# A change to a kernel

A Trainium2 kernel in Tile for eight cores. Each change is traced through the code before it is run; then its result is given, and at the end why.

## The inputs

From the reference program:

~~~python
kernel_name = 'mk_seq_preln_d1_jaxref_r8_30cbd6'
_drawn_inputs = setup_float32
def setup_float32(seed: int=0):
    np.random.seed(seed)
    _w = jnp.asarray
    def _L0_attn_setup():
        import jax, jax.numpy as jnp
        import numpy as np
        DIM = 128
        B, N = (8, 512)
        EPS = 1e-06
        key = jax.random.key(0)
        k1, k2, k3, k4 = jax.random.split(key, 4)
        x = jax.random.normal(k1, (B, N, DIM), dtype=jnp.float32)
        s = 1.0 / np.sqrt(DIM)
        W_qkv = jax.random.uniform(k2, (3 * DIM, DIM), jnp.float32, -s, s)
        W_out = jax.random.uniform(k3, (DIM, DIM), jnp.float32, -s, s)
        b_out = jax.random.uniform(k4, (DIM,), jnp.float32, -s, s)
        return {'x': x, 'W_qkv': W_qkv, 'W_out': W_out, 'b_out': b_out}
    _L0_attn_in = _L0_attn_setup()
    def _L0_ffn_setup():
        import math
        import jax, jax.numpy as jnp
        from jax import lax
        import numpy as np
        E = 16
        K = 2
        CF = 1.25
        key = jax.random.key(0)
        k0, k1, k2, k3, k4 = jax.random.split(key, 5)
        B, S, D, H = (2, 256, 128, 128)
        scale = 0.02
        return {'x': jax.random.normal(k0, (B, S, D), dtype=jnp.float32), 'router_w': jax.random.normal(k1, (D, E), dtype=jnp.float32) * scale, 'gate_w': jax.random.normal(k2, (E, D, H), dtype=jnp.float32) * scale, 'up_w': jax.random.normal(k3, (E, D, H), dtype=jnp.float32) * scale, 'down_w': jax.random.normal(k4, (E, H, D), dtype=jnp.float32) * scale}
    _L0_ffn_in = _L0_ffn_setup()
    _d = {'L0_attn_x': _L0_attn_in['x'], 'L0_attn_W_qkv': _L0_attn_in['W_qkv'], 'L0_attn_W_out': _L0_attn_in['W_out'], 'L0_attn_b_out': _L0_attn_in['b_out'], 'L0_ffn_router_w': _L0_ffn_in['router_w'], 'L0_ffn_gate_w': _L0_ffn_in['gate_w'], 'L0_ffn_up_w': _L0_ffn_in['up_w'], 'L0_ffn_down_w': _L0_ffn_in['down_w']}
    _x0 = _d['L0_attn_x']
    _d['L0_attn_x'] = jax.random.normal(jax.random.fold_in(jax.random.key(0), 1), (16, 256, 128), dtype=_x0.dtype)
    del _x0
    return _d
def setup_float32(seed=0):
    import zlib
    import numpy as np
    out = dict(_drawn_inputs(seed))
    spreads = {}
    factors = {'L0_ffn_router_w': 8.0, 'L0_ffn_gate_w': 8.0, 'L0_ffn_up_w': 8.0, 'L0_ffn_down_w': 8.0}
    for name, (base, spread) in spreads.items():
        noise = np.random.default_rng([zlib.crc32(name.encode()), seed]).standard_normal(out[name].shape)
        drawn = base * np.exp(spread * noise) if base else spread * noise
        out[name] = jnp.asarray(drawn.astype(out[name].dtype))
    for name, factor in factors.items():
        out[name] = (out[name] * factor).astype(out[name].dtype)
    return out
def setup_inputs():
    return {k: jnp.asarray(v).astype(jnp.bfloat16) for k, v in setup_float32(0).items()}
~~~

## The kernel

This version passes the check below.

~~~python
import itertools
import struct
import concourse.bass as bass
import concourse.tile as tile
from concourse import mybir
from concourse.libnrt import CoreAddress, get_dma_mask_from_physical
from concourse.replica_groups import logical_to_physical_core_id
F32 = mybir.dt.float32
BF16 = mybir.dt.bfloat16
AF = mybir.ActivationFunctionType
OP = mybir.AluOpType
AX = mybir.AxisListType
ET = mybir.EngineType
D = 128
E = 16
CAP = 640.0
OUT = 2
EPS_HI = struct.unpack("<f", struct.pack("<I", struct.unpack("<I", struct.pack("<f", 1e-6))[0] & 0xFFFF0000))[0]
ALL = ("core_a", "core_b", "hbm")
def input_shard_spec():
    return {"L0_attn_x": (ALL, None, None)}
def kernel(tc: tile.TileContext, ins: dict, outs: list) -> None:
    nc = tc.nc
    x_d = ins["L0_attn_x"]
    wqkv_d = ins["L0_attn_W_qkv"]
    wout_d = ins["L0_attn_W_out"]
    bout_d = ins["L0_attn_b_out"]
    rw_d = ins["L0_ffn_router_w"]
    gw_d = ins["L0_ffn_gate_w"]
    uw_d = ins["L0_ffn_up_w"]
    dw_d = ins["L0_ffn_down_w"]
    out = outs[0]
    V, S, G, T = nc.vector, nc.scalar, nc.gpsimd, nc.tensor
    with (
        tc.sbuf_pool(name="const", bufs=1) as cp,
        tc.sbuf_pool(name="work", bufs=1) as wp,
        tc.sbuf_pool(name="moe", bufs=3) as mp,
        tc.psum_pool(name="psR", bufs=1) as pr_,
        tc.psum_pool(name="psA", bufs=1, reuse_waits="tile") as pa,
        tc.manual_schedule(engines={ET.PE, ET.Activation, ET.DVE, ET.Pool, ET.SP}),
    ):
        x_sb = wp.tile([128, 2, 2, D], BF16, name="x_sb")
        nc.sync.dma_start(
            out=x_sb[:].rearrange("p b j d -> p b (j d)"),
            in_=x_d[:, :, :].rearrange("b (p j) d -> p b (j d)", j=2),
        )
        wout = cp.tile([128, D], BF16, name="wout")
        S.dma_start(out=wout[:], in_=wout_d[:, :])
        wqkv = cp.tile([128, 3, D], BF16, name="wqkv")
        nc.sync.dma_start(out=wqkv[:], in_=wqkv_d[:, :].rearrange("(c e) d -> e c d", c=3))
        bout = cp.tile([128, D], BF16, name="bout")
        nc.sync.dma_start(out=bout[:], in_=bout_d[:].partition_broadcast(128))
        rw = cp.tile([128, E], BF16, name="rw")
        nc.sync.dma_start(out=rw[:], in_=rw_d[:, :])
        gw = cp.tile([128, E, D], BF16, name="gw")
        uw = cp.tile([128, E, D], BF16, name="uw")
        dw = cp.tile([128, E, D], BF16, name="dw")
        for h in range(2):
            s = slice(8 * h, 8 * h + 8)
            nc.sync.dma_start(out=gw[:, s, :], in_=gw_d[s, :, :].rearrange("e d h -> d e h"))
            nc.sync.dma_start(out=uw[:, s, :], in_=uw_d[s, :, :].rearrange("e d h -> d e h"))
        nc.sync.dma_start(out=dw[:], in_=dw_d[:, :, :].rearrange("e d h -> d e h"))
        S.preload_act_table(AF.Sqrt)
        idb = cp.tile([128, 128], BF16, name="idb")
        eps1 = cp.tile([128, 1], F32, name="eps1")
        ones = cp.tile([128, 128], BF16, name="ones")
        mean_w = cp.tile([128, 128], BF16, name="mean_w")
        tri = cp.tile([128, 2, 128], BF16, name="tri")
        sel = cp.tile([8, 8], BF16, name="sel")
        vo = wp.tile([128, 4, 130], BF16, name="vo")
        V.memset(eps1[:], 1e-5)
        onef = cp.tile([1, 128], F32, name="onef")
        V.memset(onef[:], 1.0)
        eps6 = cp.tile([1, 2], BF16, name="eps6")
        V.memset(eps6[:, 0:1], EPS_HI)
        V.memset(eps6[:, 1:2], 1e-6 - EPS_HI)
        V.memset(ones[:], 1.0)
        V.memset(tri[:], 1.0)
        V.memset(mean_w[:], 1.0 / D)
        V.memset(sel[:], 1.0)
        V.memset(vo[:, :, 128:129], 1.0)
        G.affine_select(
            out=idb[:], in_=ones[:], pattern=[[1, 128]], base=0, channel_multiplier=-1,
            compare_op=OP.is_equal, fill=0.0,
        )
        x4 = x_sb[:].rearrange("p b j d -> p (b j) d")
        def bank(tag, shape, dt, name):
            return pa.tile(shape, dt, name=name, tag=tag)
        warm = pa.tile([128, 128], F32, name="warm", tag="W")
        def spin(n):
            for _ in range(n):
                T.matmul(warm[:], lhsT=ones[:], rhs=ones[:], start=True, stop=True)
        spin(24)
        def ln_sqrt(mv, rs, b):
            S.activation(out=rs[:, 2 * b:2 * b + 2, :], in_=mv[:, :, 1:2], func=AF.Sqrt, bias=eps1[:])
        def ln_apply(mv, rs, src, dst, b):
            V.reciprocal(out=rs[:, 2 * b:2 * b + 2, :], in_=rs[:, 2 * b:2 * b + 2, :])
            for j in range(2):
                t = 2 * b + j
                V.tensor_scalar(
                    out=dst[:, t, :], in0=src[:, t, :], scalar1=mv[:, j, 0:1], scalar2=rs[:, t, :],
                    op0=OP.subtract, op1=OP.mult,
                )
        B2 = range(2)
        rs1 = wp.tile([128, 4, 1], F32, name="rs1")
        xn = wp.tile([128, 4, D], BF16, name="xn")
        xnT = wp.tile([128, 4, 128], BF16, name="xnT")
        k_sb = wp.tile([128, 4, 128], BF16, name="k_sb")
        qT = wp.tile([128, 512], BF16, name="qT")
        kvw = wp.tile([128, 2, 130], BF16, name="kvw")
        wT_ps = pr_.tile([128, 3, 128], BF16, name="wT_ps", tag="rA")
        wT = cp.tile([128, 4, 128], BF16, name="wT")
        wvo_ps = pa.tile([128, 128], F32, name="wvo_ps", tag="V0")
        def bn(src, st, b):
            for j in range(2):
                V.bn_stats(out=st[:, j, :], in_=src[:, 2 * b + j, :])
        def aggr(st, mv):
            for j in range(2):
                V.bn_aggr(out=mv[:, j, :], in_=st[:, j, :])
        st1 = [wp.tile([128, 2, 6], F32, name=f"st1{b}") for b in B2]
        mv1 = [wp.tile([128, 2, 2], F32, name=f"mv1{b}") for b in B2]
        bn(x4, st1[0], 0)
        aggr(st1[0], mv1[0])
        bn(x4, st1[1], 1)
        T.transpose(wT_ps[:, 2, :], wout[:], idb[:])
        T.transpose(wT_ps[:, 0, :], wqkv[:, 0, :], idb[:])
        T.transpose(wT_ps[:, 1, :], wqkv[:, 1, :], idb[:])
        spin(4)
        ln_sqrt(mv1[0], rs1, 0)
        S.copy(out=wT[:, 3, :], in_=wT_ps[:, 2, :])
        S.copy(out=wT[:, 0:2, :], in_=wT_ps[:, 0:2, :])
        ln_apply(mv1[0], rs1, x4, xn, 0)
        aggr(st1[1], mv1[1])
        T.matmul(wvo_ps[:], lhsT=wqkv[:, 2, :], rhs=wT[:, 3, :], start=True, stop=True)
        ln_sqrt(mv1[1], rs1, 1)
        idf = cp.tile([128, 128], F32, name="idf")
        G.tensor_copy(out=idf[:], in_=idb[:])
        rwf = cp.tile([128, E], F32, name="rwf")
        G.tensor_copy(out=rwf[:], in_=rw[:])
        xb = wp.tile([128, 4, D], F32, name="xb")
        for b in B2:
            G.tensor_tensor(
                out=xb[:, 2 * b:2 * b + 2, :], in0=x4[:, 2 * b:2 * b + 2, :],
                in1=bout[:].unsqueeze(1).broadcast_to([128, 2, D]), op=OP.add,
            )
        for i in range(2):
            G.affine_select(
                out=tri[:, i, :], in_=tri[:, i, :], pattern=[[1, 128]], base=0, channel_multiplier=-1,
                compare_op=OP.is_gt if i == 0 else OP.is_ge, fill=0.0,
            )
        strict, incl = tri[:, 0, :], tri[:, 1, :]
        pid = nc.sync.partition_id()
        G.affine_select(
            out=sel[:], in_=sel[:], pattern=[[1, 8]], base=0, channel_multiplier=-1, compare_op=OP.is_gt, fill=0.0
        )
        selc = cp.tile([8, 1], BF16, name="selc")
        nc.sync.dma_start(out=selc[:], in_=sel[:, bass.ds(pid, 1)])
        pert = cp.tile([1, 4, E], F32, name="pert")
        G.iota(pert[:], pattern=[[0, 4], [1, E]], base=0, channel_multiplier=0, allow_small_or_imprecise_dtypes=True)
        G.tensor_scalar(out=pert[:], in0=pert[:], scalar1=-2.0e-6, scalar2=0.0, op0=OP.mult, op1=OP.add)
        every = [wp.tile([128, 8, 2, D], BF16, name=f"every{b}") for b in B2]
        cm_ps = pr_.tile([128, E], F32, name="cm_ps", tag="rA")
        rwc = cp.tile([128, E], F32, name="rwc")
        v_ps, num_ps, xnT_ps = [], [], []
        def xn_transpose(b):
            xnT_ps.append(bank(f"X{b}", [128, 2, 128], BF16, f"xnT_ps{b}"))
            for j in range(2):
                T.transpose(xnT_ps[b][:, j, :], xn[:, 2 * b + j, :], idb[:])
        k_ps, q_ps = [], []
        def keys(b):
            k_ps.append(bank(f"V{b}", [128, 2, 128], F32, f"k_ps{b}"))
            for j in range(2):
                T.matmul(k_ps[b][:, j, :], lhsT=xnT[:, 2 * b + j, :], rhs=wT[:, 1, :], start=True, stop=True)
        def relu_k(b):
            V.tensor_scalar(
                out=k_sb[:, 2 * b:2 * b + 2, :], in0=k_ps[b][:], scalar1=0.0, scalar2=1e-6, op0=OP.max, op1=OP.add
            )
        def values(b):
            v_ps.append(bank(f"X{b}", [128, 2, 128], F32, f"v_ps{b}"))
            for j in range(2):
                T.matmul(v_ps[b][:, j, :], lhsT=xnT[:, 2 * b + j, :], rhs=wT[:, 2, :], start=True, stop=True)
        def queries(b):
            q_ps.append(bank(f"Q{b}", [128, 256], F32, f"q_ps{b}"))
            T.matmul(
                q_ps[b][:], lhsT=wT[:, 0, :], rhs=xnT[:, 2 * b:2 * b + 2, :].rearrange("p t c -> p (t c)"),
                start=True, stop=True,
            )
        def v_evac(b):
            S.copy(out=vo[:, 2 * b:2 * b + 2, 0:128], in_=v_ps[b][:])
        def key_value(b):
            kvw_ps = bank(f"V{b}", [128, 129], F32, f"kvw_ps{b}")
            for j in range(2):
                T.matmul(kvw_ps[:], lhsT=k_sb[:, 2 * b + j, :], rhs=vo[:, 2 * b + j, 0:129], start=(j == 0), stop=(j == 1))
            S.copy(out=kvw[:, b, 0:129], in_=kvw_ps[:])
        def den_eps(b):
            n = bank(f"Q{b}", [128, 2, 256], F32, f"num_ps{b}")
            num_ps.append(n)
            for j in range(2):
                for i in range(2):
                    T.matmul(
                        n[:, j, 128:129], lhsT=ones[0:1, :], rhs=eps6[:, i:i + 1],
                        start=(i == 0 and j == 0), stop=False, skip_group_check=True,
                    )
        def numerator(b):
            for j in range(2):
                t = 2 * b + j
                T.matmul(
                    num_ps[b][:, j, 0:129], lhsT=qT[:, 128 * t:128 * t + 128], rhs=kvw[:, b, 0:129],
                    start=False, stop=True, skip_group_check=True,
                )
        xn_transpose(0)
        S.copy(out=wT[:, 2, :], in_=wvo_ps[:])
        V.tensor_copy(out=xnT[:, 0:2, :], in_=xnT_ps[0][:])
        ln_apply(mv1[1], rs1, x4, xn, 1)
        spin(3)
        T.matmul(cm_ps[:], lhsT=mean_w[:], rhs=rw[:], start=True, stop=True)
        keys(0)
        relu_k(0)
        values(0)
        queries(0)
        V.tensor_scalar(out=qT[:, 0:256], in0=q_ps[0][:], scalar1=0.0, scalar2=1e-6, op0=OP.max, op1=OP.add)
        V.tensor_tensor(out=rwc[:], in0=rwf[:], in1=cm_ps[:], op=OP.subtract)
        xn_transpose(1)
        v_evac(0)
        S.copy(out=xnT[:, 2:4, :], in_=xnT_ps[1][:])
        spin(2)
        key_value(0)
        den_eps(0)
        queries(1)
        keys(1)
        numerator(0)
        values(1)
        S.activation(out=qT[:, 256:512], in_=q_ps[1][:], func=AF.Relu)
        G.tensor_scalar(out=qT[:, 256:512], in0=qT[:, 256:512], scalar1=1e-6, scalar2=None, op0=OP.add)
        x1 = wp.tile([128, 4, D], F32, name="x1")
        z = wp.tile([128, 4, 1], F32, name="z")
        rs2 = wp.tile([128, 4, 1], F32, name="rs2")
        xn2 = wp.tile([128, 4, D], BF16, name="xn2")
        xTf = wp.tile([128, 4, 128], F32, name="xTf")
        xTb = wp.tile([128, 512], BF16, name="xTb")
        lgc = pr_.tile([128, 8, E], F32, name="lgc", tag="rA")
        lg, cnt_ps = lgc[:, 0:4, :], lgc[0:1, 4:8, :].rearrange("p (b k) e -> p b (k e)", b=2)
        def recip_den(b):
            s = slice(2 * b, 2 * b + 2)
            V.reciprocal(out=z[:, s, :], in_=num_ps[b][:, :, 128:129])
        def x1_transpose(b):
            ps = bank(f"X{b}", [128, 2, 128], F32, f"x1T{b}")
            for j in range(2):
                T.transpose(ps[:, j, :], x1[:, 2 * b + j, :], idf[:])
            return ps
        def logits(b):
            for t in (2 * b, 2 * b + 1):
                T.matmul(
                    lgc[:, t, :], lhsT=xTf[:, t, :], rhs=rwc[:], start=False, stop=True, skip_group_check=True
                )
        def xn2_transpose(b):
            xT = bank(f"Q{b}", [128, 2, 128], BF16, f"xT{b}")
            for j in range(2):
                T.transpose(xT[:, j, :], xn2[:, 2 * b + j, :], idb[:])
            return xT
        def residual1(t):
            V.scalar_tensor_tensor(
                out=x1[:, t, :], in0=num_ps[t // 2][:, t % 2, 0:128], scalar=z[:, t, :], in1=xb[:, t, :],
                op0=OP.mult, op1=OP.add,
            )
        T.matmul(
            lg, lhsT=onef[:], rhs=pert[:].rearrange("p t e -> p (t e)"), start=True, stop=False, skip_group_check=True
        )
        recip_den(0)
        relu_k(1)
        v_evac(1)
        key_value(1)
        den_eps(1)
        spin(4)
        numerator(1)
        residual1(0)
        residual1(1)
        st2 = [wp.tile([128, 2, 6], F32, name=f"st2{b}") for b in B2]
        mv2 = [wp.tile([128, 2, 2], F32, name=f"mv2{b}") for b in B2]
        bn(x1, st2[0], 0)
        aggr(st2[0], mv2[0])
        recip_den(1)
        ps0 = x1_transpose(0)
        ln_sqrt(mv2[0], rs2, 0)
        residual1(2)
        V.reciprocal(out=rs2[:, 0:2, :], in_=rs2[:, 0:2, :])
        residual1(3)
        bn(x1, st2[1], 1)
        aggr(st2[1], mv2[1])
        S.copy(out=xTf[:, 0:2, :], in_=ps0[:])
        spin(10)
        for t, tag in ((2, "X1"), (3, "V1")):
            ps1 = bank(tag, [128, 128], F32, f"x1T{t}")
            T.transpose(ps1[:], x1[:, t, :], idf[:])
            S.copy(out=xTf[:, t, :], in_=ps1[:])
        G.tensor_scalar(
            out=xn2[:, 0, :], in0=x1[:, 0, :], scalar1=mv2[0][:, 0, 0:1], scalar2=rs2[:, 0, :],
            op0=OP.subtract, op1=OP.mult,
        )
        GP, UP, SG, US = {}, {}, {}, {}
        gbanks, ubanks = itertools.cycle(("V0", "W", "Q0")), itertools.cycle(("X0", "V1", "X1", "Q1"))
        def project(ps, w, e, b):
            c = slice(0, 512) if b is None else slice(256 * b, 256 * b + 256)
            T.matmul(ps[:, c], lhsT=w[:, e, :], rhs=xTb[:, c], start=True, stop=True, skip_group_check=True)
        def gate(e, b=None):
            if e not in GP:
                GP[e] = bank(next(gbanks), [128, 512], F32, f"g_ps{e}")
            project(GP[e], gw, e, b)
        def up(e, b=None):
            if e not in UP:
                UP[e] = bank(next(ubanks), [128, 512], F32, f"u_ps{e}")
            project(UP[e], uw, e, b)
        logits(0)
        ln_sqrt(mv2[1], rs2, 1)
        V.tensor_scalar(
            out=xn2[:, 1, :], in0=x1[:, 1, :], scalar1=mv2[0][:, 1, 0:1], scalar2=rs2[:, 1, :],
            op0=OP.subtract, op1=OP.mult,
        )
        xT0 = xn2_transpose(0)
        logits(1)
        S.copy(out=xTb[:, 0:256], in_=xT0[:].rearrange("p t c -> p (t c)"))
        S.preload_act_table_set("silu_and_others")
        gate(0, 0)
        up(0, 0)
        ln_apply(mv2[1], rs2, x1, xn2, 1)
        xT1 = xn2_transpose(1)
        gate(1, 0), up(1, 0)
        gate(2, 0), up(2, 0)
        m8 = wp.tile([128, 4, 8], F32, name="m8")
        for t in range(4):
            V.max(out=m8[:, t, :], in_=lgc[:, t, :])
        V.tensor_copy(out=xTb[:, 256:512], in_=xT1[:].rearrange("p t c -> p (t c)"))
        h_all = wp.tile([128, E, 512], BF16, name="h_all")
        hw = wp.tile([128, 4, E, 128], BF16, name="hw")
        WB = wp.tile([128, 4, E, 128], BF16, name="WB")
        def silu(e):
            SG[e] = mp.tile([128, 512], BF16, name="sg", bufs=6)
            S.activation(out=SG[e][:], in_=GP[e][:], func=AF.Silu)
        def evac(e):
            US[e] = mp.tile([128, 512], BF16, name="us", bufs=4)
            S.copy(out=US[e][:], in_=UP[e][:])
        def mul(eng, e):
            u = US[e] if e in US else UP[e]
            eng.tensor_tensor(out=h_all[:, e, :], in0=u[:], in1=SG[e][:], op=OP.mult)
        def weigh(eng, t, a, b):
            eng.tensor_tensor(
                out=hw[:, t, a:b, :], in0=h_all[:, a:b, 128 * t:128 * t + 128], in1=WB[:, t, a:b, :], op=OP.mult
            )
        oh = wp.tile([128, 4, 2, E], BF16, name="oh")
        oht = oh[:].rearrange("p t k e -> p t (k e)")
        dl = wp.tile([128, 4, E + 1], F32, name="dl")
        th = wp.tile([128, 4, E + 1], F32, name="th")
        om = wp.tile([128, 4, E + 1], F32, name="om")
        r = wp.tile([128, 4, E + 1], F32, name="r")
        w2 = wp.tile([128, 4, 1], F32, name="w2")
        zn = wp.tile([128, 4, 1], F32, name="zn")
        zs = wp.tile([128, 4, 1], F32, name="zs")
        xz = wp.tile([128, 2, D], BF16, name="xz")
        ohe = wp.tile([128, 4, 2, E], F32, name="ohe")
        wk = wp.tile([128, 4, 2, E], F32, name="wk")
        wmf = wp.tile([128, OUT], F32, name="wmf")
        sc = wp.tile([128, OUT, D], BF16, name="sc")
        wm = wp.tile([128, 8, 4, 2], BF16, name="wm")
        wr = wp.tile([8, 8, 128], BF16, name="wr")
        cntf = wp.tile([1, 2, 32], BF16, name="cntf")
        allc = wp.tile([8, 2, 32], BF16, name="allc")
        V.tensor_tensor(
            out=oh[:], in0=lg.unsqueeze(2).broadcast_to([128, 4, 2, E]),
            in1=m8[:, :, 0:2].unsqueeze(3).broadcast_to([128, 4, 2, E]), op=OP.is_equal,
        )
        V.tensor_tensor(out=dl[:, :, E:E + 1], in0=m8[:, :, 1:2], in1=m8[:, :, 0:1], op=OP.subtract)
        V.tensor_tensor(
            out=dl[:, :, 0:E], in0=lg, in1=m8[:, :, 0:1].broadcast_to([128, 4, E]), op=OP.subtract
        )
        V.tensor_tensor(out=dl[:], in0=dl[:], in1=rs2[:].broadcast_to([128, 4, E + 1]), op=OP.mult)
        gate(0, 1)
        silu(0)
        for b in B2:
            for j in range(2):
                T.matmul(
                    cnt_ps[:, b, :], lhsT=ones[:, 0:1], rhs=oht[:, 2 * b + j, :], start=False, stop=(j == 1),
                    skip_group_check=True,
                )
        V.tensor_copy(out=cntf[:], in_=cnt_ps)
        up(0, 1)
        S.activation(out=th[:], in_=dl[:], func=AF.Tanh, scale=0.5)
        gate(1, 1)
        silu(1)
        up(1, 1), gate(2, 1)
        silu(2)
        with tc.collective(replica_groups=[list(range(8))], shared_outs=[allc[:]], sems=1) as cc:
            (recv,) = cc.sems
            inc = cc.remote_dma_broadcast_einops(
                allc[:].rearrange("p b f -> p (b f)"), cntf[:].rearrange("p b f -> p (b f)"), remote_sem=recv,
                repeat="R p f -> S (R p) f",
            )
            cc.wait_inc(recv, inc, acquire=[allc[:]])
        G.tensor_scalar(out=om[:], in0=th[:], scalar1=-1.0, scalar2=1.0, op0=OP.mult, op1=OP.add)
        G.tensor_scalar(out=w2[:], in0=th[:, :, E:E + 1], scalar1=1.0, scalar2=None, op0=OP.add)
        G.tensor_tensor(out=ohe[:, :, 1, :], in0=oh[:, :, 1, :], in1=w2[:].broadcast_to([128, 4, E]), op=OP.mult)
        G.tensor_copy(out=ohe[:, :, 0, :], in_=oh[:, :, 0, :])
        mul(V, 0)
        V.reciprocal(out=r[:, :, E:E + 1], in_=om[:, :, E:E + 1])
        G.tensor_tensor(
            out=ohe[:, :, 1, :], in0=ohe[:, :, 1, :], in1=r[:, :, E:E + 1].broadcast_to([128, 4, E]), op=OP.mult
        )
        gate(3)
        silu(3)
        cum_ps = pr_.tile([128, 2, 2, 32], F32, name="cum_ps", tag="rA")
        ohv = oh[:].rearrange("p (b j) k e -> p b j (k e)", b=2)
        def acc(o, l, rhs, first=False, last=False):
            T.matmul(o, lhsT=l, rhs=rhs, start=first, stop=last, skip_group_check=True)
        acc(cum_ps[:], strict, ohv[:, :, 1:2, :].broadcast_to([128, 2, 2, 32]), first=True)
        acc(cum_ps[:, :, 0, :], strict, ohv[:, :, 0, :])
        acc(cum_ps[:, :, 1, :], incl, ohv[:, :, 0, :])
        for j in range(2):
            acc(cum_ps[:, 1, :, :], ones[:], ohv[:, 0, j:j + 1, :].broadcast_to([128, 2, 32]))
        for b in B2:
            acc(
                cum_ps[:].rearrange("p b j f -> p (b j) f"), selc[:].broadcast_to([8, 128]),
                allc[:, b:b + 1, :].broadcast_to([8, 4, 32]), last=(b == 1),
            )
        mul(V, 1)
        V.scalar_tensor_tensor(
            out=wk[:].rearrange("p t k e -> p t (k e)"), in0=cum_ps[:].rearrange("p b j f -> p (b j) f"), scalar=CAP,
            in1=ohe[:].rearrange("p t k e -> p t (k e)"), op0=OP.is_lt, op1=OP.mult,
        )
        V.tensor_tensor(
            out=wm[:].rearrange("p l t g -> p t g l"),
            in0=wk[:, :, 0, :].rearrange("p t (g l) -> p t g l", g=2),
            in1=wk[:, :, 1, :].rearrange("p t (g l) -> p t g l", g=2), op=OP.add,
        )
        G.tensor_tensor(out=wmf[:], in0=wk[:, 3, 0, 0:OUT], in1=wk[:, 3, 1, 0:OUT], op=OP.add)
        gate(4)
        silu(4)
        up(2, 1)
        mul(V, 2)
        up(3), gate(5)
        evac(3)
        mul(G, 3)
        silu(5)
        V.reciprocal(out=r[:, :, 0:E], in_=om[:, :, 0:E])
        wr_ps = pr_.tile([8, 8, 128], BF16, name="wr_ps", tag="rA")
        for l in range(8):
            T.transpose(wr_ps[:, l, :], wm[:, l, :, :].rearrange("p t g -> p (t g)"), idb[:])
        V.tensor_copy(out=wr[:], in_=wr_ps[:])
        for g in range(2):
            for t in range(4):
                row = 2 * t + g
                lo = OUT if (t, g) == (3, 0) else 0
                nc.sync.dma_start(
                    out=WB[:, t, 8 * g + lo:8 * g + 8, :].rearrange("p e c -> p (e c)"),
                    in_=wr[row:row + 1, lo:8, :].rearrange("o l c -> o (l c)").unsqueeze(1).broadcast_to(
                        [1, 128, 128 * (8 - lo)]
                    ),
                )
        up(5), up(4)
        evac(5)
        mul(G, 5)
        mul(V, 4)
        V.tensor_reduce(out=zn[:], in_=r[:, :, 0:E], axis=AX.X, op=OP.add)
        gate(6)
        silu(6)
        up(6)
        mul(V, 6)
        V.tensor_scalar(out=zn[:], in0=zn[:], scalar1=2.0, scalar2=-16.0, op0=OP.mult, op1=OP.add)
        G.tensor_tensor(out=xz[:], in0=x1[:, 0:2, :], in1=zn[:, 0:2, :].broadcast_to([128, 2, D]), op=OP.mult)
        gate(7)
        silu(7)
        up(7), gate(8)
        silu(8)
        mul(V, 7)
        up(8)
        V.reciprocal(out=zs[:], in_=zn[:])
        mul(V, 8)
        gate(9)
        silu(9)
        up(9), gate(10)
        silu(10)
        mul(V, 9)
        up(10), gate(11)
        silu(11)
        o_ps = [None] * 4
        def down(t, a, z, first=False, last=False):
            for e in range(a, z):
                T.matmul(
                    o_ps[t][:], lhsT=hw[:, t, e, :], rhs=dw[:, e, :], start=(first and e == a), stop=(last and e == z - 1),
                    skip_group_check=True,
                )
        def finish(t):
            S.mul(every[t // 2][:, 0, t % 2, :], o_ps[t][:], zs[:, t, :])
        def finish_add(t):
            V.scalar_tensor_tensor(
                out=every[t // 2][:, 0, t % 2, :], in0=o_ps[t][:], scalar=zs[:, t, :], in1=x1[:, t, :], op0=OP.mult, op1=OP.add
            )
        def residual_in(t):
            T.matmul(o_ps[t][:], lhsT=idb[:], rhs=xz[:, t, :], start=False, stop=False, skip_group_check=True)
        weigh(G, 0, 0, 5)
        mul(V, 10)
        weigh(V, 0, 5, 8)
        up(11), gate(12)
        evac(11)
        mul(G, 11)
        silu(12)
        weigh(V, 1, 0, 8)
        up(12), gate(13)
        silu(13)
        mul(V, 12)
        up(13), gate(14)
        evac(13)
        silu(14)
        o_ps[0] = pr_.tile([128, 128], F32, name="o_ps0", tag="rA")
        up(14), gate(15)
        SG[15] = mp.tile([128, 512], BF16, name="sg", bufs=6)
        US[15] = mp.tile([128, 512], BF16, name="us", bufs=4)
        mul(G, 13)
        weigh(G, 2, 0, 3)
        weigh(G, 3, 4, 8)
        weigh(G, 3, 8, 10)
        weigh(V, 2, 3, 8)
        mul(V, 14)
        up(15)
        for b in B2:
            c = slice(256 * b, 256 * b + 256)
            S.activation(out=SG[15][:, c], in_=GP[15][:, c], func=AF.Silu)
            S.copy(out=US[15][:, c], in_=UP[15][:, c])
        def mul_last(b):
            c = slice(256 * b, 256 * b + 256)
            V.tensor_tensor(out=h_all[:, 15, c], in0=US[15][:, c], in1=SG[15][:, c], op=OP.mult)
        for t in (1, 2):
            o_ps[t] = bank(next(gbanks), [128, 128], F32, f"o_ps{t}")
        o_ps[3] = bank(next(ubanks), [128, 128], F32, "o_ps3")
        out3 = bank(next(ubanks), [128, 4, 128], F32, "out3")
        def outputs(a, z):
            for e in range(a, z):
                T.matmul(
                    out3[:, e, :], lhsT=h_all[:, e, 384:512], rhs=dw[:, e, :], start=True, stop=True,
                    skip_group_check=True,
                )
        def weigh_outputs(a, z):
            for e in range(a, z):
                S.mul(sc[:, e, :], out3[:, e, :], wmf[:, e:e + 1])
        def add_outputs(a, z):
            for e in range(a, z):
                T.matmul(o_ps[3][:], lhsT=idb[:], rhs=sc[:, e, :], start=(e == 0), stop=False, skip_group_check=True)
        down(0, 0, 8, first=True)
        residual_in(0)
        down(1, 0, 8, first=True)
        residual_in(1)
        mul_last(0)
        down(2, 3, 8, first=True)
        outputs(0, OUT)
        weigh_outputs(0, OUT)
        weigh(V, 0, 8, 12)
        weigh(V, 0, 12, 16)
        down(0, 8, 12)
        down(0, 12, 16, last=True)
        finish(0)
        weigh(V, 1, 8, 12)
        weigh(V, 1, 12, 16)
        down(2, 0, 3)
        down(1, 8, 12)
        down(1, 12, 16, last=True)
        finish(1)
        add_outputs(0, OUT)
        mul_last(1)
        weigh(V, 3, OUT, 4)
        weigh(V, 2, 8, 12)
        down(2, 8, 12)
        down(3, OUT, 8)
        weigh(V, 2, 12, 16)
        down(2, 12, 16, last=True)
        weigh(V, 3, 10, 12)
        down(3, 8, 12)
        weigh(V, 3, 12, 16)
        finish_add(2)
        down(3, 12, 16, last=True)
        finish_add(3)
        parts = [(0, 0, 1), (0, 1, 1), (1, 0, 1), (1, 1, 1)]
        with tc.collective(
            replica_groups=[list(range(8))], shared_outs=[ev[:, 1:, :, :] for ev in every], sems=4
        ) as cc:
            for arm in tc.SwitchCoreId([ET.Pool], n=128):
                rank = arm.logical % 8
                phys = [
                    logical_to_physical_core_id(arm.logical - rank + q, arm.node_id_4) for q in range(8)
                ]
                masks = [get_dma_mask_from_physical(p, phys[0]) for p in phys]
                peer = CoreAddress.from_physical(phys[0])
                if rank == 0:
                    cc.wait_entry_barrier(synchronizes=[])
                for i, (b, j, n) in enumerate(parts):
                    if rank > 0:
                        cc.remote_dma(
                            every[b][:, rank, j:j + n, :].rearrange("p j d -> p (j d)"),
                            every[b][:, 0, j:j + n, :].rearrange("p j d -> p (j d)"),
                            remote_sem=cc.sems[i], pid=peer.pnc, routing_id=peer.rid, dma_engine_mask=masks[rank],
                        )
                    else:
                        cc.wait_inc(
                            cc.sems[i], sum(bin(m).count("1") for m in masks[1:]),
                            acquire=[every[b][:, 1:, j:j + n, :]],
                        )
        o_v = out[:, :, :].rearrange("(r b) (p j) d -> b p r (j d)", b=2, j=2)
        def store(eng, b, r0, r1):
            eng.dma_start(out=o_v[b][:, r0:r1, :], in_=every[b][:, r0:r1, :, :].rearrange("p r j d -> p r (j d)"))
        for arm in tc.SwitchCoreId([ET.SP], n=128):
            if arm.logical % 8 == 0:
                store(nc.sync, 0, 0, 1)
                store(nc.sync, 0, 1, 8)
                store(nc.sync, 1, 0, 1)
                store(nc.sync, 1, 1, 8)
~~~

## The check

Each version is built for the chip and then run in the instruction-level simulator with its race detector on. The run must end, and the outputs must be finite and agree with the reference within bounds. A version can fail by a data race, a semaphore race, a deadlock, NaN or inf, wrong values, a read of memory that it has not written, or a refusal by the build. The simulator fills memory that was never written with NaN and refuses most reads of bytes that still belong to an earlier tile. Tile gives a tile its slot at its first write; tiles of one tag take their slots in the order in which the code first writes them, while other ready work may be reordered; a deadlock over slots is found when the kernel is built. The race detector takes semaphore waits and drains, with what follows from them, as order. Queue order serves between TensorE's matmuls and transposes, except in the row-tile case below; on another engine it does not order a compute instruction's write after an earlier compute instruction's read, whatever the distance. It also counts as data races, when nothing orders them, two engines on one PSUM bank and 32-partition quadrant, reads included; two matmuls from different row tiles of one tiling mode into one bank and quadrant; and two Pool instructions in which different Q7 cores both read or both write the same 16 partitions, the cores being counted from each operand's start partition. A wait on an engine's compute instruction covers its earlier compute instructions. Most reads of SBUF or PSUM bytes last written under another tensor's name are refused, padding included.

## Change 1, to the kernel above

~~~diff
--- before.py
+++ after.py
@@ -14,7 +14,7 @@
 D = 128
 E = 16
 CAP = 640.0
-OUT = 2
+OUT = 3
 EPS_HI = struct.unpack("<f", struct.pack("<I", struct.unpack("<I", struct.pack("<f", 1e-6))[0] & 0xFFFF0000))[0]
 ALL = ("core_a", "core_b", "hbm")
 def input_shard_spec():
@@ -564,12 +564,12 @@
         finish(1)
         add_outputs(0, OUT)
         mul_last(1)
-        weigh(V, 3, OUT, 4)
         weigh(V, 2, 8, 12)
         down(2, 8, 12)
-        down(3, OUT, 8)
         weigh(V, 2, 12, 16)
         down(2, 12, 16, last=True)
+        down(3, OUT, 8)
+        weigh(V, 3, OUT, 4)
         weigh(V, 3, 10, 12)
         down(3, 8, 12)
         weigh(V, 3, 12, 16)
~~~

### Trace

1. The hunks.
 - Hunk 1: `OUT = 2` becomes `OUT = 3`. It touches the shapes of `wmf` and `sc`, the `wmf` sum over `wk[:, 3, 0, 0:OUT]`, the start `lo` of the `WB` DMA for (t, g) = (3, 0), the loops of `outputs`, `weigh_outputs`, `add_outputs`, and the ranges `weigh(V, 3, OUT, 4)` and `down(3, OUT, 8)`.
 - Hunk 2: `weigh(V, 3, OUT, 4)` leaves its place after `mul_last(1)`. `down(3, OUT, 8)` moves to after `down(2, 12, 16, last=True)`, and the weigh now comes after it. Buffers: `hw[:, 3, 3, :]` and the PSUM tile `o_ps[3]`.

2. Shapes with OUT = 3. `wmf` is [128, 3] F32, 12 bytes. `sc` is [128, 3, 128] BF16, 768 bytes, 256 more than before. `wmf` reads `wk[:, 3, 0, 0:3]` and `wk[:, 3, 1, 0:3]` on Pool, both SBUF, and `wk` is written whole by the V `scalar_tensor_tensor`. Growth is small, and the operands are legal for Pool.

3. Does `out3` hold three experts? It is `[128, 4, 128]` F32, 2 KiB, exactly one bank. `outputs(0, 3)` writes `out3[:, 0..2, :]`, each with `start=True`. The PSUM page of the Trainium skill says that such a matmul clears bits of the whole bank but not data, so the earlier columns keep their values, as nothing accumulates there. `weigh_outputs(0, 3)` reads columns 0 to 2 only. This closes.

4. Does `sc` reach `o_ps[3]` complete? `weigh_outputs` writes `sc[:, 0]`, `sc[:, 1]`, `sc[:, 2]`. `add_outputs(0, 3)` reads the same three, with `start=(e == 0)` on the first only. `outputs` reads `h_all[:, e, 384:512]` for e = 0, 1, 2, which `mul(V, 0)`, `mul(V, 1)`, `mul(V, 2)` wrote. Closed.

5. `WB` for t = 3, g = 0: row = 6, lo = 3. The destination is `WB[:, 3, 3:8, :]`, 5 × 128 = 640 elements; the source is `wr[6:7, 3:8, :]` broadcast to `128 * (8 - lo)` = 640. The counts agree. `WB[:, 3, 2, :]` is no longer written; the readers for t = 3 now begin at expert 3, so nobody misses it.

6. Who writes `hw[:, 3, e, :]`? By hand, over the code:
 - `weigh(G, 3, 4, 8)`: e = 4 to 7.
 - `weigh(G, 3, 8, 10)`: e = 8, 9.
 - `weigh(V, 3, OUT, 4)` = `weigh(V, 3, 3, 4)`: e = 3.
 - `weigh(V, 3, 10, 12)` and `weigh(V, 3, 12, 16)`: e = 10 to 15.
 So e = 3 has one writer only, the moved V instruction.

7. Who reads it, and when? `down(3, 3, 8)` runs `for e in range(a, z)` with e = 3, 4, ..., 7. Its first trip is `lhsT=hw[:, t, e, :]` with t = 3, e = 3: `hw[:, 3, 3, :]`. The middle trip e = 5 reads what `weigh(G, 3, 4, 8)` wrote earlier, and so does the last trip, e = 7. In the new text the first trip stands before `weigh(V, 3, OUT, 4)`.

8. Could the framework still put the weigh first? Dependences come from tile accesses as traced, in code order. At the matmul there is no earlier write of `hw[:, 3, 3, :]`, so no RAW wait exists. When the weigh is traced afterwards, the earlier reader gives a WAR edge: V waits for the TensorE read. The edge therefore fixes the wrong order on every schedule, and there is no data race, since the pair is ordered.

9. Could those bytes hold something else? `hw` comes from `wp` with `bufs=1` and a name of its own, and is allocated once. No previous iteration exists. Its slot exists since the first weigh, `weigh(G, 0, 0, 5)`, but the columns of [3, 3] have not been written. The matmul reads never-written bytes, which the simulator fills with NaN.

10. Remaining places. `o_ps[3]` accumulates from `add_outputs` (first flag) through `down(3, 3, 8)`, `down(3, 8, 12)` and `down(3, 12, 16, last=True)`: the flags are unaffected by the move. `down(2, ...)` writes another PSUM tile. No wait cycle arises: V's moved weigh waits for the matmul, which waits only on earlier work. The bank rotation is unchanged.

11. Weighing. The enlarged `OUT` holds up in shapes, DMA counts and banks. The one certain fault is the read of `hw[:, 3, 3, :]` by `down(3, OUT, 8)` ahead of its only writer, on all schedules. It is met as a read of unwritten memory. The forecast is that the read itself is reported first, with NaN as the lesser alternative.

Verdict before the run: it reads memory that it has not written, or goes out of bounds (chance of passing: 3 in 100).

### Result

The version read memory that it had not written, or went out of bounds.

~~~text
concourse.bass_interp.WorkerFailure: Worker process crashed during simulation: 1 (exit code 1), 2 (exit code 1), 3 (exit code 1), 4 (exit code 1), 5 (exit code 1), 6 (exit code 1), 7 (exit code 1), 8 (exit code 1)
Worker 1 raised RuntimeError: Attempt to read data for sbuf tensor hw_384 (id: 54) accessed memory that's uninitialized
(The other workers' errors are in this exception's `raised`, and on stderr.)
~~~

## Why change 1 failed

Another version passed the same check. Against the failing version:

~~~diff
--- before.py
+++ after.py
@@ -568,8 +568,8 @@
         down(2, 8, 12)
         weigh(V, 2, 12, 16)
         down(2, 12, 16, last=True)
+        weigh(V, 3, OUT, 4)
         down(3, OUT, 8)
-        weigh(V, 3, OUT, 4)
         weigh(V, 3, 10, 12)
         down(3, 8, 12)
         weigh(V, 3, 12, 16)
~~~

With `OUT = 3`, the slice `hw[:, 3, 3, :]` has one writer, `weigh(V, 3, OUT, 4)`: the Pool calls `weigh(G, 3, 4, 8)` and `weigh(G, 3, 8, 10)` cover experts 4 to 9, and the other Vector calls for t = 3 cover 10 to 15. The change put `down(3, OUT, 8)` before that call. Its first trip, e = 3, takes `lhsT=hw[:, t, e, :]` from bytes that no instruction has written.

The rule comes from the code and the message: a read traced before its only write has no producer to wait for, so the later write can only be ordered behind it. `hw` is allocated once, under its own name, so the bytes are fresh. The simulator stopped there: `hw_384` "accessed memory that's uninitialized". The message names the tensor, not the instruction; this matmul must be the reader, since only `down` reads `hw` and every other slice that a `down` call reads is weighed before it.

The repair's single hunk moves `weigh(V, 3, OUT, 4)` back in front of `down(3, OUT, 8)`. That is a cure: the matmul now depends on the product it needs. The original kernel had the same order, with the weigh first.

A chip would be harmed too, though not run: the matmul would add stale SBUF contents times `dw[:, 3, :]` into `o_ps[3]`, and expert 3's true product for those tokens would be lost.

The trace in hindsight. Steps 6 and 7 decided it: the list of writers leaves expert 3 of t = 3 to one Vector call, and the hand-run first trip of `down(3, 3, 8)` reads it before that call. Step 8 rightly shows that the dependence becomes write-after-read, so no schedule rescues it.

The recounts hold: 5 × 128 = 640 elements in step 5, 256 bytes of growth in step 2, 2 KiB for `out3` in step 3. 

The passing version keeps `OUT = 3`, so it settles the doubts of steps 2 to 5 about `wmf`, `sc`, `out3` and the shorter `WB` transfer. The crash confirms step 11's ranking of the read ahead of NaN.

To carry over. When calls that produce and consume slices of one tile are reordered, list every writer of each slice the consumer's loop touches, and check that each stands before the consumer in code order; a sole writer moved behind its reader leaves an unwritten read.
